# A change to a kernel

A Trainium2 kernel in raw Bass. Each change is traced through the code before it is run; then its result is given, and at the end why.

## The inputs

From the reference program:

~~~python
kernel_name = 'mk_conv_preact_d1_conv_nchw384_946706'
_drawn_inputs = setup_inputs
def setup_inputs(seed: int = 0):
    np.random.seed(seed)
    _w = jnp.asarray
    def _rec_inputs():
        import jax
        import jax.numpy as jnp
        _gk = jax.random.key(seed)
        x = -4.65e-05 + 0.9999 * jax.random.normal(jax.random.fold_in(_gk, 1), (32, 384, 64, 64), jnp.float32)
        return x
    x = _rec_inputs()
    def _L0_conv_setup():
        import jax, jax.numpy as jnp
        from jax import lax
        import numpy as np
        H, W = (64, 64)
        K = 5
        SIGMA = 0.5
        CHAN_PER_POS = 8
        INIT_STRIDE = 16
        BATCH = 32
        def _num_offsets(h, w, s):
            ny = (h - s) // s * 2 + 1
            nx = (w - s) // s * 2 + 1
            return (ny, nx, ny * nx - 1)
        def _displace(x, off_int):
            _, _, _, h, w = x.shape
            def shift_one(xp, dxy):
                dx, dy = (dxy[0], dxy[1])
                ys = jnp.arange(h) - dy
                xs = jnp.arange(w) - dx
                ym = (ys >= 0) & (ys < h)
                xm = (xs >= 0) & (xs < w)
                ysc = jnp.clip(ys, 0, h - 1)
                xsc = jnp.clip(xs, 0, w - 1)
                out = xp[:, :, ysc][:, :, :, xsc]
                return out * (ym[:, None] & xm[None, :]).astype(xp.dtype)
            return jax.vmap(shift_one, in_axes=(1, 0), out_axes=1)(x, off_int)
        key = jax.random.key(seed)
        k1, k2 = jax.random.split(key)
        ny, nx, npos = _num_offsets(H, W, INIT_STRIDE)
        C = npos * CHAN_PER_POS
        x = jax.random.normal(k1, (BATCH, C, H, W), dtype=jnp.float32)
        offs = []
        for ih in range(-(ny // 2), ny // 2 + 1):
            for iw in range(-(nx // 2), nx // 2 + 1):
                if ih == 0 and iw == 0:
                    continue
                offs.append([iw * INIT_STRIDE, ih * INIT_STRIDE])
        offset = jnp.asarray(np.array(offs, dtype=np.float32))
        offset = offset + jax.random.uniform(k2, offset.shape, dtype=jnp.float32, minval=-0.4, maxval=0.4)
        return {'x': x, 'offset': offset}
    _L0_conv_all = _L0_conv_setup()
    _L0_conv_in = {k: v for k, v in _L0_conv_all.items() if k in ('offset', )}
    del _L0_conv_all
    return {
        "x": x,
        "L0_conv_offset": _L0_conv_in["offset"],
    }
def setup_inputs(seed=0):
    import zlib
    import numpy as np
    out = dict(_drawn_inputs(seed))
    spreads = {}
    factors = {}
    for name, (base, spread) in spreads.items():
        noise = np.random.default_rng([zlib.crc32(name.encode()), seed]).standard_normal(out[name].shape)
        drawn = base * np.exp(spread * noise) if base else spread * noise
        out[name] = jnp.asarray(drawn.astype(out[name].dtype))
    for name, factor in factors.items():
        out[name] = (out[name] * factor).astype(out[name].dtype)
    return out
~~~

## The kernel

This version passes the check below.

~~~python
import concourse.bass as bass
from concourse import mybir
from contextlib import ExitStack
F32 = mybir.dt.float32
F16 = mybir.dt.float16
I32 = mybir.dt.int32
ALU = mybir.AluOpType
ACT = mybir.ActivationFunctionType
AX = mybir.AxisListType
BATCH, CH, HW = 32, 384, 64
P = 128
POSITIONS = 48
B = 2
LANES = 4
R = 4
BLOCKS = HW // R
SUPER = 24
NSUPER = CH // SUPER
Q = SUPER // LANES
POS = 3
QP = Q // POS
GROUPS = 2
QG = Q // GROUPS
ROW = R * HW
STEP = Q * ROW
HALF = QG * ROW
CHUNK = HALF // 2
STEPS = BATCH // B
TOTAL = NSUPER * STEPS
SLOTS = 16
QUAD = 4
AHEAD = 10
DRAIN = 3
KINDS = R + 1
TAPS = 5
EPS = 1e-5
ROUND = 12582912.0
FAR = 200.0
def displaced_conv(nc: bass.Bass, x: bass.AP, offset: bass.AP, out: bass.AP):
    def tiled(a):
        return a.rearrange("(m b) (s q a) (h r) w -> m b s (a h) q (r w)", b=B, s=NSUPER, q=Q, a=LANES, r=R)
    x_t, out_t = tiled(x), tiled(out)
    off_row = offset.rearrange("(o p) k -> o (p k)", o=1)
    with ExitStack() as ctx:
        def sb(name, shape, dt=F32):
            return ctx.enter_context(nc.sbuf_tensor(name, shape, dt))
        def sem(name):
            return ctx.enter_context(nc.semaphore(name))
        xin = sb("xin", [P, SLOTS, Q, ROW])
        norm = sb("norm", [P, 2, R, Q * HW])
        norm_hi = sb("norm_hi", [P, 2, R, Q * HW], F16)
        norm_lo = sb("norm_lo", [P, 2, R, Q * HW], F16)
        y = sb("y", [P, 2, POS, R, LANES, 32])
        stats = sb("stats", [P, 4, 2, 2 * GROUPS, 6])
        both = sb("both", [P, 2, QUAD * GROUPS, 3])
        mean_sq = sb("mean_sq", [P, 2, QUAD * GROUPS])
        minus_mean = sb("minus_mean", [P, 2, QUAD * GROUPS])
        inner = sb("inner", [P, 2, QUAD * GROUPS])
        spread = sb("spread", [P, 2, QUAD * GROUPS])
        var = sb("var", [P, 2, QUAD * GROUPS])
        rstd = sb("rstd", [P, 2, QUAD * GROUPS])
        bias = sb("bias", [P, 2, QUAD * GROUPS])
        mhalf = sb("mhalf", [P, QUAD * GROUPS])
        ones = sb("ones", [P, P])
        next_hi = sb("next_hi", [P, POS, R, P], F16)
        next_lo = sb("next_lo", [P, POS, R, P], F16)
        ay_hi = sb("ay_hi", [P, POS, R, P], F16)
        ay_lo = sb("ay_lo", [P, POS, R, P], F16)
        ax = sb("ax", [P, POS, P])
        lane_i = sb("lane_i", [P, 1], I32)
        lane = sb("lane", [P, 1])
        half_lane = sb("half_lane", [P, 1])
        low_a = sb("low_a", [P, 1])
        low = sb("low", [P, 1])
        image = sb("image", [P, 1])
        same = sb("same", [P, B])
        back = sb("back", [P, 1])
        column_i = sb("column_i", [P, P // B, B], I32)
        column = sb("column", [P, P // B, B])
        grid_i = sb("grid_i", [P, KINDS, HW], I32)
        grid = sb("grid", [P, KINDS, HW])
        src_i = sb("src_i", [P, KINDS], I32)
        src = sb("src", [P, KINDS])
        off = sb("off", [P, POSITIONS, 2])
        offc = sb("offc", [P, POSITIONS, 2])
        rnd_a = sb("rnd_a", [P, POSITIONS, 2])
        rnd = sb("rnd", [P, POSITIONS, 2])
        sub = sb("sub", [P, POSITIONS, 2])
        tap = sb("tap", [P, TAPS, POSITIONS * 2])
        tap_sq = sb("tap_sq", [P, TAPS, POSITIONS * 2])
        tap_e = sb("tap_e", [P, TAPS, POSITIONS * 2])
        tap_sum = sb("tap_sum", [P, POSITIONS, 2])
        tap_inv = sb("tap_inv", [P, POSITIONS, 2])
        shift5 = sb("shift5", [P, POSITIONS, KINDS])
        sub5 = sb("sub5", [P, POSITIONS, KINDS])
        inv5 = sb("inv5", [P, POSITIONS, KINDS])
        place5 = sb("place5", [P, POSITIONS, KINDS])
        ok_lo = sb("ok_lo", [P, POSITIONS, KINDS])
        ok_hi = sb("ok_hi", [P, POSITIONS, KINDS])
        valid5 = sb("valid5", [P, POSITIONS, KINDS])
        gain5 = sb("gain5", [P, POSITIONS, KINDS])
        t_int = sb("t_int", [P, POS, KINDS, HW])
        t_full = sb("t_full", [P, POS, KINDS, HW])
        t_isq = sb("t_isq", [P, POS, KINDS, HW])
        t_fsq = sb("t_fsq", [P, POS, KINDS, HW])
        t_exp = sb("t_exp", [P, POS, KINDS, HW])
        t_msk = sb("t_msk", [P, POS, KINDS, HW])
        t_val = sb("t_val", [P, POS, KINDS, HW])
        t_hi = sb("t_hi", [P, POS, R, HW], F16)
        t_lo = sb("t_lo", [P, POS, R, HW], F16)
        yp = ctx.enter_context(nc.psum_tensor("yp", [P, LANES, 512], F32))
        xp = [ctx.enter_context(nc.psum_tensor(f"xp{k}", [P, QP, R, HW], F32)) for k in range(POS)]
        sp_ = ctx.enter_context(nc.psum_tensor("sp_", [P, 512], F32))
        loaded = [sem(f"loaded{i}") for i in range(SLOTS)]
        stored = [sem(f"stored{i}") for i in range(SLOTS)]
        off_loaded = sem("off_loaded")
        bn_done = sem("bn_done")
        stats_ready = sem("stats_ready")
        stat_summed = sem("stat_summed")
        sums_ready = sem("sums_ready")
        small = sem("small")
        coef_ready = sem("coef_ready")
        norm_ready = sem("norm_ready")
        hi0_ready = sem("hi0_ready")
        hi1_ready = sem("hi1_ready")
        lo_ready = sem("lo_ready")
        y_done = sem("y_done")
        y_ready = sem("y_ready")
        x_done = sem("x_done")
        result_ready = sem("result_ready")
        consts = sem("consts")
        filled = sem("filled")
        shifts = sem("shifts")
        prep = sem("prep")
        taps_sq = sem("taps_sq")
        taps_exp = sem("taps_exp")
        dist_ready = sem("dist_ready")
        sq_ready = sem("sq_ready")
        exp_ready = sem("exp_ready")
        made = sem("made")
        t_hi_ready = sem("t_hi_ready")
        t_lo_ready = sem("t_lo_ready")
        next_hi_ready = sem("next_hi_ready")
        next_lo_ready = sem("next_lo_ready")
        mats_ready = sem("mats_ready")
        ax_ready = sem("ax_ready")
        block = ctx.enter_context(nc.Block())
        SMALLS = 6
        MADES = 2
        MATS = 2
        IOTAS = 2 * LANES + 1 + LANES + 2 * 2
        FILLS = 3
        def run(step):
            def superblock(c, head=False, tail=False):
                for s in range(STEPS):
                    step(c, s, head, tail)
            superblock(0, head=True)
            with nc_engine[0].Fori(1, NSUPER - 1) as c:
                superblock(c)
            superblock(NSUPER - 1, tail=True)
        nc_engine = [None]
        @block.sync
        def _(sync):
            sync.dma_start(off[:, :, :], off_row.to_broadcast([P, 2 * POSITIONS])).then_inc(off_loaded, 16)
            def load(c, s):
                for b in range(B):
                    sync.dma_start(xin[b:P:B, s], x_t[s, b, c]).then_inc(loaded[s], 16)
            def store(c, s):
                for b in range(B):
                    sync.dma_start(out_t[s, b, c], xin[b:P:B, s]).then_inc(stored[s], 16)
            def body(c, head=False, tail=False):
                for s in range(STEPS):
                    sync.wait_ge(result_ready, POS * (STEPS * c + s + 2))
                    store(c, s)
                    back_s = (s - DRAIN) % SLOTS
                    if s >= DRAIN and not tail:
                        sync.wait_ge(stored[back_s], 16 * B * (c + 1))
                        load(c + 1, back_s)
                    if s < DRAIN and not head:
                        sync.wait_ge(stored[back_s], 16 * B * c)
                        load(c, back_s)
            for s in range(SLOTS):
                load(0, s)
            body(0, head=True)
            with sync.Fori(1, NSUPER - 1) as c:
                body(c)
            body(NSUPER - 1, tail=True)
            for s in range(SLOTS):
                sync.wait_ge(stored[s], 16 * B * NSUPER)
        @block.gpsimd
        def _(pool):
            nc_engine[0] = pool
            for a in range(LANES):
                rows = slice(32 * a, 32 * a + 32)
                pool.iota(grid_i[rows, 0:R, :], pattern=[[1, R], [-1, R], [-R, BLOCKS]], base=0,
                          channel_multiplier=R // B).then_inc(consts, 1)
                pool.iota(src_i[rows, 0:R], pattern=[[1, R]], base=0, channel_multiplier=R // B).then_inc(consts, 1)
                pool.iota(lane_i[rows], pattern=[[0, 1]], base=0, channel_multiplier=1).then_inc(consts, 1)
            pool.wait_ge(consts, 3 * LANES)
            pool.iota(column_i[:], pattern=[[0, P // B], [1, B]], base=0, channel_multiplier=0).then_inc(consts, 1)
            pool.wait_ge(consts, 3 * LANES + 1)
            for q in range(QP):
                rows = slice(64 * q, 64 * q + 64)
                pool.iota(grid_i[rows, R:KINDS, :], pattern=[[0, 1], [-1, HW]], base=0,
                          channel_multiplier=1).then_inc(consts, 1)
                pool.iota(src_i[rows, R:KINDS], pattern=[[0, 1]], base=0, channel_multiplier=1).then_inc(consts, 1)
            pool.wait_ge(consts, IOTAS)
            pool.memset(mhalf[:, :], -0.5).then_inc(filled, 1)
            pool.memset(ax[:], 0.0).then_inc(filled, 1)
            def distances(c):
                if c is 0:
                    pool.wait_ge(shifts, 1)
                else:
                    pool.wait_ge(mats_ready, MATS * c)
                at = bass.ds(POS * c, POS)
                pool.tensor_tensor(t_int[:], grid[:, None, :, :].to_broadcast([P, POS, KINDS, HW]),
                                   shift5[:, at, :].unsqueeze(3).to_broadcast([P, POS, KINDS, HW]),
                                   ALU.add).then_inc(dist_ready, 1)
                pool.wait_ge(dist_ready, 2 * c + 1)
                pool.tensor_tensor(t_full[:], t_int[:],
                                   sub5[:, at, :].unsqueeze(3).to_broadcast([P, POS, KINDS, HW]),
                                   ALU.add).then_inc(dist_ready, 1)
            def low_matrices(c):
                pool.wait_ge(t_hi_ready, c + 1)
                pool.tensor_tensor(t_lo[:], t_val[:, :, 0:R], t_hi[:], ALU.subtract).then_inc(t_lo_ready, 1)
            def square_means(pair, j):
                pool.wait_ge(bn_done, 2 * GROUPS * 2 * (pair + 1))
                means = stats[:, j].rearrange("p t g s -> p (t g) s")
                pool.tensor_tensor(means[:, :, 0:6:3], means[:, :, 1:6:3], means[:, :, 1:6:3],
                                   ALU.mult).then_inc(stats_ready, 1)
            def coefficients(quad, v):
                mean = both[:, v, :, 1]
                pool.wait_ge(sums_ready, 2 * (quad + 1))
                pool.tensor_tensor(mean_sq[:, v], mean, mean, ALU.mult).then_inc(small, 1)
                pool.tensor_scalar(minus_mean[:, v], mean, -1.0, 0.0, ALU.mult, ALU.add).then_inc(small, 1)
                pool.tensor_scalar(inner[:, v], both[:, v, :, 2], 2.0 / CHUNK, EPS, ALU.mult,
                                   ALU.add).then_inc(small, 1)
                pool.wait_ge(small, SMALLS * quad + 3)
                pool.tensor_tensor(spread[:, v], inner[:, v], both[:, v, :, 0], ALU.add).then_inc(small, 1)
                pool.wait_ge(small, SMALLS * quad + 4)
                pool.tensor_tensor(var[:, v], spread[:, v], mean_sq[:, v], ALU.subtract).then_inc(small, 1)
                pool.wait_ge(small, SMALLS * quad + 5)
                pool.tensor_tensor(rstd[:, v], var[:, v], mhalf[:, :], ALU.pow).then_inc(small, 1)
                pool.wait_ge(small, SMALLS * quad + 6)
                pool.tensor_tensor(bias[:, v], minus_mean[:, v], rstd[:, v], ALU.mult).then_inc(coef_ready, 1)
            def low_part(t, v, g, first=False):
                if g == 0:
                    pool.wait_ge(hi0_ready, t + 1)
                    if not first:
                        pool.wait_ge(y_done, t - 1)
                else:
                    pool.wait_ge(hi1_ready, t + 1)
                    pool.wait_ge(norm_ready, GROUPS * (t + 1))
                cols = slice(QG * HW * g, QG * HW * (g + 1))
                pool.tensor_tensor(norm_lo[:, v, :, cols], norm[:, v, :, cols], norm_hi[:, v, :, cols],
                                   ALU.subtract).then_inc(lo_ready, 1)
            distances(0)
            square_means(0, 0)
            square_means(1, 1)
            coefficients(0, 0)
            low_matrices(0)
            square_means(2, 2)
            square_means(3, 3)
            for g in range(GROUPS):
                low_part(0, 0, g, first=True)
            def step(c, s, head, tail):
                t, quad = STEPS * c + s, QUAD * c + s // QUAD
                more = not (tail and s == STEPS - 1)
                for g in range(GROUPS):
                    if more:
                        low_part(t + 1, (s + 1) % 2, g, first=head and s == 0)
                if s % QUAD == 1 and not (tail and s // QUAD + 1 >= STEPS // QUAD):
                    coefficients(quad + 1, (s // QUAD + 1) % 2)
                if s % 2 == 0 and not (tail and s // 2 + 4 >= STEPS // 2):
                    square_means(STEPS // 2 * c + s // 2 + 4, s // 2 % 4)
                if not tail:
                    if s == 3:
                        distances(c + 1)
                    if s == 8:
                        low_matrices(c + 1)
            run(step)
        @block.vector
        def _(dve):
            nc_engine[0] = dve
            n = [0]
            def own(ins):
                n[0] += 1
                ins.then_inc(prep, 1)
            def settle():
                dve.wait_ge(prep, n[0])
            def tsc(o, i, s1, s2, op0, op1):
                own(nc.vector.tensor_scalar(o, i, s1, s2, op0, op1))
            def shift_and_fraction():
                dve.wait_ge(consts, IOTAS)
                own(nc.vector.tensor_copy(lane[:], lane_i[:]))
                own(nc.vector.tensor_copy(column[:], column_i[:]))
                own(nc.vector.tensor_copy(grid[:], grid_i[:]))
                own(nc.vector.tensor_copy(src[:], src_i[:]))
                settle()
                tsc(half_lane[:], lane[:], 0.5, -0.25, ALU.mult, ALU.add)
                settle()
                tsc(low_a[:], half_lane[:], ROUND, 0.0, ALU.add, ALU.add)
                settle()
                tsc(low[:], low_a[:], -ROUND, 0.0, ALU.add, ALU.add)
                settle()
                own(nc.vector.scalar_tensor_tensor(out=image[:], in0=low[:], scalar=-2.0, in1=lane[:],
                                                   op0=ALU.mult, op1=ALU.add))
                settle()
                own(nc.vector.tensor_copy(same[:, 1:2], image[:]))
                tsc(same[:, 0:1], image[:], -1.0, 1.0, ALU.mult, ALU.add)
                tsc(back[:], image[:], -float(R // B), 0.0, ALU.mult, ALU.add)
                settle()
                nc.vector.tensor_scalar(ones[:].rearrange("p (n b) -> p n b", b=B), column[:], image[:, 0:1],
                                        1.0 / 256, ALU.is_equal, ALU.mult).then_inc(filled, 1)
                tsc(grid[:, 0:R], grid[:, 0:R], back[:, 0:1], 0.0, ALU.add, ALU.add)
                tsc(src[:, 0:R], src[:, 0:R], back[:, 0:1], 0.0, ALU.add, ALU.add)
                dve.wait_ge(off_loaded, 16)
                tsc(offc[:], off[:], FAR, -FAR, ALU.min, ALU.max)
                settle()
                tsc(rnd_a[:], offc[:], ROUND, 0.0, ALU.add, ALU.add)
                settle()
                tsc(rnd[:], rnd_a[:], -ROUND, 0.0, ALU.add, ALU.add)
                settle()
                own(nc.vector.tensor_tensor(sub[:], offc[:], rnd[:], ALU.subtract))
                for kind in range(KINDS):
                    own(nc.vector.tensor_copy(shift5[:, :, kind], rnd[:, :, 1 if kind < R else 0]))
                settle()
                for kind in range(KINDS):
                    own(nc.vector.tensor_copy(sub5[:, :, kind], sub[:, :, 1 if kind < R else 0]))
                for k in range(TAPS):
                    tsc(tap[:, k, :], sub[:].rearrange("p n k -> p (n k)"), float(k - TAPS // 2), 0.0, ALU.add, ALU.add)
                settle()
                nc.vector.engine_nop().then_inc(shifts, 1)
                nc.vector.engine_nop().then_inc(taps_sq, 1)
            def all_gains():
                own(nc.vector.tensor_tensor(place5[:], shift5[:],
                                            src[:, None, :].to_broadcast([P, POSITIONS, KINDS]), ALU.add))
                settle()
                tsc(ok_lo[:], place5[:], 0.0, 0.0, ALU.is_ge, ALU.add)
                tsc(ok_hi[:], place5[:], float(HW - 1), 0.0, ALU.is_le, ALU.add)
                dve.wait_ge(taps_exp, 1)
                own(nc.vector.tensor_reduce(tap_sum[:].rearrange("p n k -> p (n k)"),
                                            tap_e[:].rearrange("p t m -> p m t"), AX.X, ALU.add))
                settle()
                own(nc.vector.reciprocal(tap_inv[:], tap_sum[:]))
                own(nc.vector.tensor_tensor(valid5[:], ok_lo[:], ok_hi[:], ALU.mult))
                settle()
                for kind in range(KINDS):
                    own(nc.vector.tensor_copy(inv5[:, :, kind], tap_inv[:, :, 1 if kind < R else 0]))
                settle()
                own(nc.vector.tensor_tensor(gain5[:], valid5[:], inv5[:], ALU.mult))
                settle()
            def values(c):
                dve.wait_ge(exp_ready, c + 1)
                if c is not 0:
                    dve.wait_ge(ax_ready, QP * c)
                nc.vector.scalar_tensor_tensor(out=t_msk[:].rearrange("p a k w -> p (a k w)"),
                                               in0=t_isq[:].rearrange("p a k w -> p (a k w)"), scalar=4.0,
                                               in1=t_exp[:].rearrange("p a k w -> p (a k w)"),
                                               op0=ALU.is_le, op1=ALU.mult).then_inc(made, 1)
                dve.wait_ge(made, MADES * c + 1)
                nc.vector.tensor_tensor(t_val[:], t_msk[:],
                                        gain5[:, bass.ds(POS * c, POS), :].unsqueeze(3).to_broadcast([P, POS, KINDS, HW]),
                                        ALU.mult).then_inc(made, 1)
            def fill_low(c):
                dve.wait_ge(t_lo_ready, c + 1)
                if c is not 0:
                    dve.wait_ge(mats_ready, MATS * c)
                for b in range(B):
                    nc.vector.tensor_scalar(next_lo[:].rearrange("p n r (m b) -> p (n r m) b", b=B)[:, :, b],
                                            t_lo[:].rearrange("p n r m -> p (n r m)"), same[:, b:b + 1], 0.0,
                                            ALU.mult, ALU.add).then_inc(next_lo_ready, 1)
            def swap_rows(c):
                if c is not 0:
                    dve.wait_ge(y_done, STEPS * c)
                dve.wait_ge(next_lo_ready, B * (c + 1))
                nc.vector.tensor_copy(ay_lo[:], next_lo[:]).then_inc(mats_ready, 1)
                dve.wait_ge(next_hi_ready, B * (c + 1))
                nc.vector.tensor_copy(ay_hi[:], next_hi[:]).then_inc(mats_ready, 1)
            def swap_columns(c):
                if c is 0:
                    dve.wait_ge(filled, FILLS)
                    dve.wait_ge(made, MADES)
                else:
                    dve.wait_ge(x_done, POS * STEPS * c)
                    dve.wait_ge(made, MADES * (c + 1))
                for q in range(QP):
                    rows = slice(64 * q, 64 * q + 64)
                    nc.vector.tensor_copy(ax[rows, :, 64 * q:64 * q + 64], t_val[rows, :, R, :]).then_inc(ax_ready, 1)
            def statistics(c, s, t, g, pair=None):
                if g == 0:
                    dve.wait_ge(loaded[s], 16 * B * (c + 1))
                if pair is not None:
                    dve.wait_ge(stat_summed, pair - 3)
                for h in range(2):
                    nc.vector.bn_stats(stats[:, s // 2 % 4, s % 2, 2 * g + h, :],
                                       xin[:, s, QG * g:QG * (g + 1)].rearrange("p q f -> p (q f)")
                                       [:, CHUNK * h:CHUNK * (h + 1)]).then_inc(bn_done, 1)
            def sums(pair, j):
                n = 2 * GROUPS
                dve.wait_ge(stat_summed, pair + 1)
                nc.vector.tensor_reduce(both[:, j // 2, n * (j % 2):n * (j % 2 + 1)],
                                        sp_[:, 0:n * 12].rearrange("p (n e f) -> p n f e", e=4, f=3),
                                        AX.X, ALU.add).then_inc(sums_ready, 1)
            def high_part(t, v, quad, cv, i, first=False):
                dve.wait_ge(coef_ready, quad + 1)
                if not first:
                    dve.wait_ge(y_done, t - 1)
                    dve.wait_ge(lo_ready, GROUPS * (t - 1))
                col = GROUPS * i + 1
                cols = slice(QG * HW, 2 * QG * HW)
                nc.vector.tensor_scalar(norm_hi[:, v, :, cols].rearrange("p r (q w) -> p q r w", w=HW),
                                        xin[:, t_slot[0], QG:].rearrange("p q (r w) -> p q r w", w=HW),
                                        rstd[:, cv, col:col + 1], bias[:, cv, col:col + 1],
                                        ALU.mult, ALU.add).then_inc(hi1_ready, 1)
            t_slot = [0]
            def add_x(t, s, k):
                dve.wait_ge(x_done, POS * t + k + 1)
                nc.vector.tensor_tensor(xin[:, s, QP * k:QP * (k + 1), :].rearrange("p q f -> p (q f)"),
                                        xp[k][:].rearrange("p q r w -> p (q r w)"),
                                        xin[:, s, QP * k:QP * (k + 1), :].rearrange("p q f -> p (q f)"),
                                        ALU.add).then_inc(result_ready, 1)
            shift_and_fraction()
            for s in range(QUAD):
                for g in range(GROUPS):
                    statistics(0, s, s, g)
            sums(0, 0)
            sums(1, 1)
            all_gains()
            values(0)
            swap_columns(0)
            fill_low(0)
            swap_rows(0)
            for s in range(QUAD, 2 * QUAD):
                for g in range(GROUPS):
                    statistics(0, s, s, g)
            t_slot[0] = 0
            high_part(0, 0, 0, 0, 0, first=True)
            for s in range(2 * QUAD, AHEAD):
                for g in range(GROUPS):
                    statistics(0, s, s, g, pair=4 if g == 0 and s == 2 * QUAD else None)
            sums(2, 2)
            nc.vector.engine_nop().then_inc(result_ready, POS)
            def step(c, s, head, tail):
                t, quad = STEPS * c + s, QUAD * c + s // QUAD
                start = head and s == 0
                far = (s + AHEAD) % STEPS
                c_far = c + (s + AHEAD) // STEPS
                more = not (tail and s + AHEAD >= STEPS)
                s_old = (s - 1) % SLOTS
                if not (tail and s == STEPS - 1):
                    nxt = (s + 1) % STEPS
                    t_slot[0] = nxt
                    high_part(t + 1, nxt % 2, QUAD * c + (s + 1) // QUAD, nxt // QUAD % 2, nxt % QUAD, start)
                if more:
                    statistics(c_far, far, t + AHEAD, 0, STEPS // 2 * c + (s + AHEAD) // 2 if far % 2 == 0 else None)
                if s == STEPS - 1 and not tail:
                    swap_rows(c + 1)
                if not start:
                    add_x(t - 1, s_old, 0)
                if more:
                    statistics(c_far, far, t + AHEAD, 1)
                if not start:
                    add_x(t - 1, s_old, 1)
                    add_x(t - 1, s_old, 2)
                if s == 0 and not head:
                    swap_columns(c)
                if s % 2 == 0 and not (tail and s // 2 + 3 >= STEPS // 2):
                    sums(STEPS // 2 * c + s // 2 + 3, (s // 2 + 3) % 4)
                if not tail:
                    if s == 6:
                        values(c + 1)
                    if s == 10:
                        fill_low(c + 1)
            run(step)
            for k in range(POS):
                add_x(TOTAL - 1, STEPS - 1, k)
        @block.scalar
        def _(act):
            nc_engine[0] = act
            act.wait_ge(taps_sq, 1)
            nc.scalar.activation(tap_sq[:], tap[:], ACT.Square).then_inc(taps_sq, 1)
            act.wait_ge(taps_sq, 2)
            nc.scalar.activation(tap_e[:], tap_sq[:], ACT.Exp, scale=-2.0).then_inc(taps_exp, 1)
            def squares(c):
                act.wait_ge(dist_ready, 2 * c + 2)
                nc.scalar.activation(t_isq[:], t_int[:], ACT.Square).then_inc(sq_ready, 1)
                nc.scalar.activation(t_fsq[:], t_full[:], ACT.Square).then_inc(sq_ready, 1)
                act.wait_ge(sq_ready, 2 * c + 2)
                nc.scalar.activation(t_exp[:], t_fsq[:], ACT.Exp, scale=-2.0).then_inc(exp_ready, 1)
            def high_matrices(c):
                act.wait_ge(made, MADES * (c + 1))
                nc.scalar.activation(t_hi[:], t_val[:, :, 0:R], ACT.Copy).then_inc(t_hi_ready, 1)
            def fill_high(c, part):
                if part == 0:
                    act.wait_ge(t_hi_ready, c + 1)
                    if c is not 0:
                        act.wait_ge(mats_ready, MATS * c)
                nc.scalar.activation(next_hi[:].rearrange("p n r (m b) -> p (n r m) b", b=B)[:, :, part],
                                     t_hi[:].rearrange("p n r m -> p (n r m)"), ACT.Identity,
                                     scale=same[:, part:part + 1]).then_inc(next_hi_ready, 1)
            def normalise(t, s, quad, g, first):
                if g == 0:
                    act.wait_ge(coef_ready, quad + 1)
                    if not first:
                        act.wait_ge(lo_ready, GROUPS * (t - 1))
                cv, col = s // QUAD % 2, GROUPS * (s % QUAD) + g
                cols = slice(QG * HW * g, QG * HW * (g + 1))
                nc.scalar.activation(norm[:, s % 2, :, cols].rearrange("p r (q w) -> p q r w", w=HW),
                                     xin[:, s, QG * g:QG * (g + 1)].rearrange("p q (r w) -> p q r w", w=HW),
                                     ACT.Identity, bias=bias[:, cv, col:col + 1],
                                     scale=rstd[:, cv, col:col + 1]).then_inc(norm_ready, 1)
            def high_part(t, s, first):
                act.wait_ge(norm_ready, GROUPS * t + 1)
                if not first:
                    act.wait_ge(y_done, t - 1)
                cols = slice(0, QG * HW)
                nc.scalar.activation(norm_hi[:, s % 2, :, cols], norm[:, s % 2, :, cols],
                                     ACT.Copy).then_inc(hi0_ready, 1)
            def copy_y(t, v, first):
                act.wait_ge(y_done, t + 1)
                if not first:
                    act.wait_ge(x_done, POS * (t - 1))
                nc.scalar.activation(y[:, v].rearrange("p k r a m -> p a (k r) m"),
                                     yp[:, :, 0:POS * P].rearrange("p a (n m) -> p a n m", m=32),
                                     ACT.Copy).then_inc(y_ready, 1)
            squares(0)
            high_matrices(0)
            act.wait_ge(filled, FILLS)
            for part in range(B):
                fill_high(0, part)
            normalise(0, 0, 0, 0, True)
            high_part(0, 0, True)
            normalise(0, 0, 0, 1, True)
            def step(c, s, head, tail):
                t = STEPS * c + s
                start = head and s == 0
                nxt = (s + 1) % STEPS
                q_next = QUAD * c + (s + 1) // QUAD
                if not (tail and s == STEPS - 1):
                    normalise(t + 1, nxt, q_next, 0, start)
                    high_part(t + 1, nxt, start)
                    normalise(t + 1, nxt, q_next, 1, start)
                copy_y(t, s % 2, head and s <= 1)
                if not tail:
                    if s == 4:
                        squares(c + 1)
                    if s == 7:
                        high_matrices(c + 1)
                    if 9 <= s < 9 + B:
                        fill_high(c + 1, s - 9)
            run(step)
        @block.tensor
        def _(pe):
            def sum_stats(pair, j, first=False):
                pe.wait_ge(stats_ready, pair + 1)
                if not first:
                    pe.wait_ge(sums_ready, pair)
                nc.tensor.matmul(sp_[:, 0:2 * GROUPS * 12], ones[:, :],
                                 stats[:, bass.ds(j, 1)].rearrange("p v t g s -> p (v t g s)"),
                                 start=True, stop=True).then_inc(stat_summed, 1)
            def y_products(t, v, first=False):
                pe.wait_ge(lo_ready, GROUPS * (t + 1))
                if not first:
                    pe.wait_ge(y_ready, t)
                for k in range(POS):
                    pairs = [(w, m, r) for r in range(R)
                             for w, m in ((norm_hi, ay_hi), (norm_hi, ay_lo), (norm_lo, ay_hi))]
                    for n, (w, m, r) in enumerate(pairs):
                        for a in range(LANES):
                            rows = slice(32 * a, 32 * a + 32)
                            last = nc.tensor.matmul(yp[:, a, P * k:P * (k + 1)], w[rows, v, r, P * k:P * (k + 1)],
                                                    m[rows, k, r, :], start=(n == 0), stop=(n == len(pairs) - 1))
                last.then_inc(y_done, 1)
            def x_products(t, v):
                pe.wait_ge(y_ready, t + 1)
                for k in range(POS):
                    pe.wait_ge(result_ready, POS * t + k + 1)
                    for r in range(R):
                        last = nc.tensor.matmul(xp[k][:, :, r, :], y[:, v, k, r].rearrange("p a m -> p (a m)"), ax[:, k],
                                                start=True, stop=True)
                    last.then_inc(x_done, 1)
            def two_steps(c, i, j, first=False, more=True):
                t = STEPS * c + 2 * i
                pe.wait_ge(mats_ready, MATS * (c + 1))
                y_products(t, 0, first)
                if not first:
                    x_products(t - 1, 1)
                y_products(t + 1, 1)
                if more:
                    sum_stats(STEPS // 2 * c + i + 4, j)
                pe.wait_ge(ax_ready, QP * (c + 1))
                x_products(t, 0)
            pe.wait_ge(filled, FILLS)
            sum_stats(0, 0, first=True)
            for j in range(1, 4):
                sum_stats(j, j)
            two_steps(0, 0, 0, first=True)
            with pe.Fori(1, 4) as j:
                two_steps(0, j, j)
            with pe.Fori(0, 4) as j:
                two_steps(0, j + 4, j)
            with pe.Fori(1, NSUPER - 1) as c:
                with pe.Fori(0, 2) as h:
                    with pe.Fori(0, 4) as j:
                        two_steps(c, 4 * h + j, j)
            with pe.Fori(0, 4) as j:
                two_steps(NSUPER - 1, j, j)
            with pe.Fori(0, 4) as j:
                two_steps(NSUPER - 1, j + 4, j, more=False)
            x_products(TOTAL - 1, 1)
_INS = ["x", "L0_conv_offset"]
def kernel(**inputs):
    import numpy as _np
    import concourse.bacc as _bacc
    from concourse import mybir as _mybir
    from concourse.bass_utils import run_bass_kernel_spmd as _run
    nc = _bacc.Bacc("TRN2", target_bir_lowering=False, num_devices=1)
    arrays, args = {}, []
    for name in _INS:
        a = _np.ascontiguousarray(inputs[name])
        arrays[f"in_{name}_dram"] = a
        args.append(nc.dram_tensor(f"in_{name}_dram", a.shape, _mybir.dt.from_np(a.dtype), kind="ExternalInput").ap())
    args.append(nc.dram_tensor("out_dram", (BATCH, CH, HW, HW), F32, kind="ExternalOutput").ap())
    displaced_conv(nc, *args)
    r = _run(nc, [arrays], core_ids=[0])
    return r.results[0]["out_dram"]
~~~

## The check

Each version is built for the chip and then run in the instruction-level simulator with its race detector on. The run must end, and the outputs must be finite and agree with the reference within bounds. A version can fail by a data race, a semaphore race, a deadlock, NaN or inf, wrong values, a read of memory that it has not written, or a refusal by the build. The simulator fills memory that was never written with NaN and refuses most reads of bytes that still belong to an earlier tile. The race detector takes semaphore waits and drains, with what follows from them, as order. Queue order serves between TensorE's matmuls and transposes, except in the row-tile case below; on another engine it does not order a compute instruction's write after an earlier compute instruction's read, whatever the distance. It also counts as data races, when nothing orders them, two engines on one PSUM bank and 32-partition quadrant, reads included; two matmuls from different row tiles of one tiling mode into one bank and quadrant; and two Pool instructions in which different Q7 cores both read or both write the same 16 partitions, the cores being counted from each operand's start partition. A wait on an engine's compute instruction covers its earlier compute instructions. Most reads of SBUF or PSUM bytes last written under another tensor's name are refused, padding included.

## Change 1, to the kernel above

~~~diff
--- before.py
+++ after.py
@@ -66,7 +66,7 @@
         next_lo = sb("next_lo", [P, POS, R, P], F16)
         ay_hi = sb("ay_hi", [P, POS, R, P], F16)
         ay_lo = sb("ay_lo", [P, POS, R, P], F16)
-        ax = sb("ax", [P, POS, P])
+        ax = sb("ax", [P, POS, HW])
         lane_i = sb("lane_i", [P, 1], I32)
         lane = sb("lane", [P, 1])
         half_lane = sb("half_lane", [P, 1])
@@ -109,8 +109,7 @@
         t_hi = sb("t_hi", [P, POS, R, HW], F16)
         t_lo = sb("t_lo", [P, POS, R, HW], F16)
         yp = ctx.enter_context(nc.psum_tensor("yp", [P, LANES, 512], F32))
-        xp = [ctx.enter_context(nc.psum_tensor(f"xp{k}", [P, QP, R, HW], F32)) for k in range(POS)]
-        sp_ = ctx.enter_context(nc.psum_tensor("sp_", [P, 512], F32))
+        xp = ctx.enter_context(nc.psum_tensor("xp", [P, 4, 2, R * HW], F32))
         loaded = [sem(f"loaded{i}") for i in range(SLOTS)]
         stored = [sem(f"stored{i}") for i in range(SLOTS)]
         off_loaded = sem("off_loaded")
@@ -149,7 +148,8 @@
         MADES = 2
         MATS = 2
         IOTAS = 2 * LANES + 1 + LANES + 2 * 2
-        FILLS = 3
+        FILLS = 2
+        ADDS = 2
         def run(step):
             def superblock(c, head=False, tail=False):
                 for s in range(STEPS):
@@ -170,7 +170,7 @@
                     sync.dma_start(out_t[s, b, c], xin[b:P:B, s]).then_inc(stored[s], 16)
             def body(c, head=False, tail=False):
                 for s in range(STEPS):
-                    sync.wait_ge(result_ready, POS * (STEPS * c + s + 2))
+                    sync.wait_ge(result_ready, ADDS * (STEPS * c + s + 2))
                     store(c, s)
                     back_s = (s - DRAIN) % SLOTS
                     if s >= DRAIN and not tail:
@@ -206,7 +206,6 @@
                 pool.iota(src_i[rows, R:KINDS], pattern=[[0, 1]], base=0, channel_multiplier=1).then_inc(consts, 1)
             pool.wait_ge(consts, IOTAS)
             pool.memset(mhalf[:, :], -0.5).then_inc(filled, 1)
-            pool.memset(ax[:], 0.0).then_inc(filled, 1)
             def distances(c):
                 if c is 0:
                     pool.wait_ge(shifts, 1)
@@ -353,7 +352,7 @@
             def values(c):
                 dve.wait_ge(exp_ready, c + 1)
                 if c is not 0:
-                    dve.wait_ge(ax_ready, QP * c)
+                    dve.wait_ge(ax_ready, c)
                 nc.vector.scalar_tensor_tensor(out=t_msk[:].rearrange("p a k w -> p (a k w)"),
                                                in0=t_isq[:].rearrange("p a k w -> p (a k w)"), scalar=4.0,
                                                in1=t_exp[:].rearrange("p a k w -> p (a k w)"),
@@ -378,15 +377,10 @@
                 dve.wait_ge(next_hi_ready, B * (c + 1))
                 nc.vector.tensor_copy(ay_hi[:], next_hi[:]).then_inc(mats_ready, 1)
             def swap_columns(c):
-                if c is 0:
-                    dve.wait_ge(filled, FILLS)
-                    dve.wait_ge(made, MADES)
-                else:
-                    dve.wait_ge(x_done, POS * STEPS * c)
-                    dve.wait_ge(made, MADES * (c + 1))
-                for q in range(QP):
-                    rows = slice(64 * q, 64 * q + 64)
-                    nc.vector.tensor_copy(ax[rows, :, 64 * q:64 * q + 64], t_val[rows, :, R, :]).then_inc(ax_ready, 1)
+                dve.wait_ge(made, MADES * (c + 1))
+                if c is not 0:
+                    dve.wait_ge(x_done, ADDS * STEPS * c)
+                nc.vector.tensor_copy(ax[:], t_val[:, :, R, :]).then_inc(ax_ready, 1)
             def statistics(c, s, t, g, pair=None):
                 if g == 0:
                     dve.wait_ge(loaded[s], 16 * B * (c + 1))
@@ -400,7 +394,7 @@
                 n = 2 * GROUPS
                 dve.wait_ge(stat_summed, pair + 1)
                 nc.vector.tensor_reduce(both[:, j // 2, n * (j % 2):n * (j % 2 + 1)],
-                                        sp_[:, 0:n * 12].rearrange("p (n e f) -> p n f e", e=4, f=3),
+                                        xp[:, 3, 1, 0:n * 12].rearrange("p (n e f) -> p n f e", e=4, f=3),
                                         AX.X, ALU.add).then_inc(sums_ready, 1)
             def high_part(t, v, quad, cv, i, first=False):
                 dve.wait_ge(coef_ready, quad + 1)
@@ -414,12 +408,14 @@
                                         rstd[:, cv, col:col + 1], bias[:, cv, col:col + 1],
                                         ALU.mult, ALU.add).then_inc(hi1_ready, 1)
             t_slot = [0]
-            def add_x(t, s, k):
-                dve.wait_ge(x_done, POS * t + k + 1)
-                nc.vector.tensor_tensor(xin[:, s, QP * k:QP * (k + 1), :].rearrange("p q f -> p (q f)"),
-                                        xp[k][:].rearrange("p q r w -> p (q r w)"),
-                                        xin[:, s, QP * k:QP * (k + 1), :].rearrange("p q f -> p (q f)"),
-                                        ALU.add).then_inc(result_ready, 1)
+            def add_x(t, s, part):
+                dve.wait_ge(x_done, ADDS * t + part + 1)
+                if part == 0:
+                    at = xin[:, s, 0:4, :].rearrange("p (k h) f -> p h k f", h=QP)
+                    nc.vector.tensor_tensor(at, xp[:, 0:2], at, ALU.add).then_inc(result_ready, 1)
+                else:
+                    at = xin[:, s, 4:6, :]
+                    nc.vector.tensor_tensor(at, xp[:, 2:4, 0], at, ALU.add).then_inc(result_ready, 1)
             shift_and_fraction()
             for s in range(QUAD):
                 for g in range(GROUPS):
@@ -440,7 +436,8 @@
                 for g in range(GROUPS):
                     statistics(0, s, s, g, pair=4 if g == 0 and s == 2 * QUAD else None)
             sums(2, 2)
-            nc.vector.engine_nop().then_inc(result_ready, POS)
+            sums(3, 3)
+            nc.vector.engine_nop().then_inc(result_ready, ADDS)
             def step(c, s, head, tail):
                 t, quad = STEPS * c + s, QUAD * c + s // QUAD
                 start = head and s == 0
@@ -456,25 +453,24 @@
                     statistics(c_far, far, t + AHEAD, 0, STEPS // 2 * c + (s + AHEAD) // 2 if far % 2 == 0 else None)
                 if s == STEPS - 1 and not tail:
                     swap_rows(c + 1)
+                if s % 2 == 1 and not (tail and s // 2 + 4 >= STEPS // 2):
+                    sums(STEPS // 2 * c + s // 2 + 4, s // 2 % 4)
                 if not start:
                     add_x(t - 1, s_old, 0)
                 if more:
                     statistics(c_far, far, t + AHEAD, 1)
                 if not start:
                     add_x(t - 1, s_old, 1)
-                    add_x(t - 1, s_old, 2)
                 if s == 0 and not head:
                     swap_columns(c)
-                if s % 2 == 0 and not (tail and s // 2 + 3 >= STEPS // 2):
-                    sums(STEPS // 2 * c + s // 2 + 3, (s // 2 + 3) % 4)
                 if not tail:
                     if s == 6:
                         values(c + 1)
                     if s == 10:
                         fill_low(c + 1)
             run(step)
-            for k in range(POS):
-                add_x(TOTAL - 1, STEPS - 1, k)
+            for part in range(ADDS):
+                add_x(TOTAL - 1, STEPS - 1, part)
         @block.scalar
         def _(act):
             nc_engine[0] = act
@@ -520,7 +516,7 @@
             def copy_y(t, v, first):
                 act.wait_ge(y_done, t + 1)
                 if not first:
-                    act.wait_ge(x_done, POS * (t - 1))
+                    act.wait_ge(x_done, ADDS * (t - 1))
                 nc.scalar.activation(y[:, v].rearrange("p k r a m -> p a (k r) m"),
                                      yp[:, :, 0:POS * P].rearrange("p a (n m) -> p a n m", m=32),
                                      ACT.Copy).then_inc(y_ready, 1)
@@ -552,11 +548,13 @@
             run(step)
         @block.tensor
         def _(pe):
-            def sum_stats(pair, j, first=False):
+            def sum_stats(pair, j, t=None):
                 pe.wait_ge(stats_ready, pair + 1)
-                if not first:
+                if t is not None:
+                    pe.wait_ge(result_ready, ADDS * (t + 1))
+                if pair is not 0:
                     pe.wait_ge(sums_ready, pair)
-                nc.tensor.matmul(sp_[:, 0:2 * GROUPS * 12], ones[:, :],
+                nc.tensor.matmul(xp[:, 3, 1, 0:2 * GROUPS * 12], ones[:, :],
                                  stats[:, bass.ds(j, 1)].rearrange("p v t g s -> p (v t g s)"),
                                  start=True, stop=True).then_inc(stat_summed, 1)
             def y_products(t, v, first=False):
@@ -572,27 +570,36 @@
                             last = nc.tensor.matmul(yp[:, a, P * k:P * (k + 1)], w[rows, v, r, P * k:P * (k + 1)],
                                                     m[rows, k, r, :], start=(n == 0), stop=(n == len(pairs) - 1))
                 last.then_inc(y_done, 1)
-            def x_products(t, v):
+            def x_products(t, v, pair=None):
                 pe.wait_ge(y_ready, t + 1)
+                pe.wait_ge(result_ready, ADDS * t + 1)
                 for k in range(POS):
-                    pe.wait_ge(result_ready, POS * t + k + 1)
+                    if k == 2:
+                        pe.wait_ge(result_ready, ADDS * (t + 1))
+                        if pair is not None:
+                            pe.wait_ge(sums_ready, pair + 1)
                     for r in range(R):
-                        last = nc.tensor.matmul(xp[k][:, :, r, :], y[:, v, k, r].rearrange("p a m -> p (a m)"), ax[:, k],
-                                                start=True, stop=True)
-                    last.then_inc(x_done, 1)
+                        for h in range(2):
+                            rows = slice(64 * h, 64 * h + 64)
+                            last = nc.tensor.matmul(xp[:, 2 * (k // 2) + h, k % 2, HW * r:HW * (r + 1)],
+                                                    y[rows, v, k, r].rearrange("p a m -> p (a m)"), ax[rows, k],
+                                                    start=True, stop=True)
+                    if k > 0:
+                        last.then_inc(x_done, 1)
             def two_steps(c, i, j, first=False, more=True):
                 t = STEPS * c + 2 * i
+                pair = STEPS // 2 * c + i + 4 if more else None
                 pe.wait_ge(mats_ready, MATS * (c + 1))
                 y_products(t, 0, first)
                 if not first:
                     x_products(t - 1, 1)
                 y_products(t + 1, 1)
                 if more:
-                    sum_stats(STEPS // 2 * c + i + 4, j)
-                pe.wait_ge(ax_ready, QP * (c + 1))
-                x_products(t, 0)
+                    sum_stats(pair, j, t)
+                pe.wait_ge(ax_ready, c + 1)
+                x_products(t, 0, pair)
             pe.wait_ge(filled, FILLS)
-            sum_stats(0, 0, first=True)
+            sum_stats(0, 0)
             for j in range(1, 4):
                 sum_stats(j, j)
             two_steps(0, 0, 0, first=True)
~~~

### Trace

1. The hunks, in order.
- `ax` shrinks from `[P, POS, P]` to `[P, POS, HW]`.
- `xp0..2` and `sp_` become one PSUM tensor `xp [P, 4, 2, 256]`.
- `FILLS` goes 3 to 2, and `ADDS = 2` is new.
- The sync wait on `result_ready` counts by `ADDS`.
- The Pool `memset(ax)` goes.
- `values` waits `ax_ready` at `c`; `swap_columns` becomes one copy.
- `sums` reads `xp[:, 3, 1, 0:48]`.
- `add_x` has two parts.
- The prologue gains `sums(3, 3)`; the nop adds 2; `sums` moves to odd steps, ahead of `add_x`.
- `copy_y` counts `x_done` by 2.
- `sum_stats` writes bank 3 and gains a `result_ready` wait; `x_products` uses 64-row tiles and gains waits; `two_steps` passes `pair`.

2. PSUM space. `yp` is 4 x 2 KiB; `xp` is 4 x 2 x 256 x 4 B = 8 KiB per partition. That is 8 banks, all used. `xp[:, b]` is exactly 2 KiB, so its second index is the bank. Each product output (64 fp32) and the statistics output (48 fp32) stays in one bank.

3. Arithmetic of the products. Before, `ax` was block diagonal: rows 64q fed columns 64q. Now tile `h` contracts rows 64h..64h+63 with `ax[rows, k]` of 64 columns, the same nonzero block. It lands in bank `2*(k//2)+h`, half `k%2`. Is the regrouping in `add_x` right? Part 0 views `xin` channels 0..3 as `(k h)` with h=2, shape `[P, h, k, 256]`, and `xp[:, 0:2]` is `[P, bank h, half k, 256]`: they match. Part 1 takes channels 4, 5 against banks 2, 3, half 0, which is k=2. One PSUM input and one SBUF input, with at most three free dims, is legal on the Vector engine.

4. Row tiles. Tile h=0 writes banks 0 and 2, and h=1 writes banks 1 and 3, so two row tiles never share a bank. `sum_stats` uses all 128 rows into bank 3, where only h=1 of the 64-row mode also writes, and waits on Vector work lie between them in both directions (step 6). The Trainium skill's PSUM page says a `first_mm` matmul clears the bank's bits and not its data. Every product here is a single `start=True` matmul, so k=0 results survive k=1 in the same bank.

5. Banks 0 to 2 against the Vector engine. `result_ready` starts at 2 from the nop, and `add_x(t, part)` brings it to 2t+3+part. `x_products(t)` waits 2t+1, meaning `add_x(t-1, 0)` is done, before banks 0, 1. It waits 2t+2, meaning `add_x(t-1, 1)`, before banks 2, 3. At t=0 these are 1 and 2, met by the nop. At t=511 they are 1023 and 1024; the preceding adds reach 1024. `x_done` rises after k=1 and k=2, so part p waits 2t+p+1. The k=1 increment also covers k=0: the Trainium skill's TensorE page says matmuls complete in program order.

6. Bank 3, now shared by statistics and products. Could `sum_stats` write while `add_x` reads? In `two_steps` with even t it waits `result_ready` 2(t+1), which is `add_x(t-1, 1)`, the last user of k=2 products. Could product k=2 of step t overwrite or collide with `sums(pair)`? It waits `sums_ready` at pair+1. The next `x_products(t+1, 1)` writes bank 3 after 2(t+2), `add_x(t, 1)`, while `sums(pair)` is already past. In the prologue, `sum_stats(1..3)` wait `sums_ready` 1..3. `sum_stats(4, 0, 0)` waits `sums_ready` 4 and `result_ready` 2, both after `sums(3)`. No unordered pair on the bank remains.

7. Does that make a cycle? Vector step t+1 (s odd) runs `sums(8c+s//2+4)` before `add_x(t, 0)`, and with i=s//2 this is the pair that `two_steps` summed. First trip: PE does y(0), y(1), `sum_stats(4)`, products k=0, 1, then waits `sums_ready` 5. Vector step 0 has no add; step 1 runs `high_part(2)` needing `y_done` 1 and `lo_ready` 2, then `sums(4)`. That needs `stat_summed` 5, and PE has issued it. Pool's `square_means(4)` is in its step 0, with bn data from steps 8, 9 in the prologue. All are reachable.

8. The superblock edge, s=15: `swap_rows(c+1)` waits `y_done` 16(c+1) ahead of `sums(8c+11)`. PE issues y(16c+15) before `sum_stats` and before the wait for `sums`, so `y_done` arrives. The other inputs, `next_lo` and `next_hi`, come from steps 9 and 10. At s=0, `swap_columns` waits `x_done` 32c: x(16c-1) runs in `two_steps(c, 0)` after y(16c), which needs only `mats_ready` from s=15. It closes.

9. Tail counts: `sums` runs at s=1, 3, 5, 7 for pairs 124..127; PE's first tail loop gives the same, and `more=False` omits the rest. The total is 128 on both sides. Prologue pairs 0..3 now match four `sums` calls.

10. Do earlier `sums` harm `both`? At s=1 pair 4 overwrites `both[:, 0, 0:4]`, read by `coefficients(0)`. Vector already waited `coef_ready` 1. Pair 6 at s=5 overwrites half 1, and `high_part(4)` at s=3 waited `coef_ready` 2. In general quad q's reader is waited for before step 4q. `coefficients(1)` at s=1 needs `sums_ready` 4, given by the prologue; later ones need pair 2q+3, summed at step 4q-1.

11. Removed memset. `ax` is now entirely written by `tensor_copy(ax[:], t_val[:, :, R, :])`, same shape, before PE passes `ax_ready` c+1. `filled` now counts `mhalf` and `ones`: 2. Pool's read of `mhalf` still has order: PE waits `filled`, then `stat_summed`, `sums_ready`, Pool. `values(c+1)` waits `ax_ready` c+1, the one increment of `swap_columns(c)`; the overwrite of `ax` follows all old reads through `x_done`.

12. Remaining counts. Sync at step T waits 2(T+2), after `add_x(T, 1)`. `copy_y(t)` waits 2(t-1), products through t-2, the last readers of `y[v]`. Each of these semaphores has one incrementing engine, apart from `filled`, which is waited at its full total.

13. Weighing: the riskiest new access is the statistics matmul into bank 3 beside the k=2 products. It is closed by `pe.wait_ge(result_ready, ADDS * (t + 1))` on one side and `pe.wait_ge(sums_ready, pair + 1)` on the other. No fault was found, so the version should pass.

Verdict before the run: it passes the check (chance of passing: 88 in 100).

### Result

The version passed the check. It also gave the right result on a Trainium2 chip.

## Why change 1 passed

A near version failed with a data race:

~~~text
PsumBankConflict: PSUM bank conflict (core 0): PE WRITE(xp0) and the earlier PE WRITE(xp0) both use PSUM bank 4, partitions 0-31, and nothing orders them: the earlier instruction is PE instruction #300 and engine PE is only synchronized with PE instructions through #148. PSUM collision: two Tensor Engine matmuls from different row tiles (stationary operands at SBUF partitions 0 and 64, tiling mode 64x128) write the same PSUM bank quadrant (partitions 0-127 and 0-127) without ordering. The PE array runs different row tiles of one tiling mode concurrently; on trn2 this is NRT error 1004 (PSUM_COLLISION) at 4 or more fp32 columns per matmul and silently wrong sums at 1-2 columns.
[cut]
~~~

From that version to this one (the hunks that bear on the fault; 10 others are left out):

~~~diff
--- before.py
+++ after.py
@@ -110,6 +110,5 @@
         t_lo = sb("t_lo", [P, POS, R, HW], F16)
         yp = ctx.enter_context(nc.psum_tensor("yp", [P, LANES, 512], F32))
-        xp = [ctx.enter_context(nc.psum_tensor(f"xp{k}", [P, QP, R, HW], F32)) for k in range(POS)]
-        sp_ = ctx.enter_context(nc.psum_tensor("sp_", [P, 512], F32))
+        xp = ctx.enter_context(nc.psum_tensor("xp", [P, 4, 2, R * HW], F32))
         loaded = [sem(f"loaded{i}") for i in range(SLOTS)]
         stored = [sem(f"stored{i}") for i in range(SLOTS)]
@@ -545,9 +549,11 @@
         @block.tensor
         def _(pe):
-            def sum_stats(pair, j, first=False):
+            def sum_stats(pair, j, t=None):
                 pe.wait_ge(stats_ready, pair + 1)
-                if not first:
+                if t is not None:
+                    pe.wait_ge(result_ready, ADDS * (t + 1))
+                if pair is not 0:
                     pe.wait_ge(sums_ready, pair)
-                nc.tensor.matmul(sp_[:, 0:2 * GROUPS * 12], ones[:, :],
+                nc.tensor.matmul(xp[:, 3, 1, 0:2 * GROUPS * 12], ones[:, :],
                                  stats[:, bass.ds(j, 1)].rearrange("p v t g s -> p (v t g s)"),
                                  start=True, stop=True).then_inc(stat_summed, 1)
@@ -565,20 +571,23 @@
                                                     m[rows, k, r, :], start=(n == 0), stop=(n == len(pairs) - 1))
                 last.then_inc(y_done, 1)
-            def x_products(t, v):
+            def x_products(t, v, pair=None):
                 pe.wait_ge(y_ready, t + 1)
+                pe.wait_ge(result_ready, ADDS * t + 1)
                 for k in range(POS):
-                    if k < 2:
-                        pe.wait_ge(result_ready, POS * t + k + 2)
+                    if k == 2:
+                        pe.wait_ge(result_ready, ADDS * (t + 1))
+                        if pair is not None:
+                            pe.wait_ge(sums_ready, pair + 1)
                     for r in range(R):
-                        for half in range(2):
-                            q = 2 * k + half
-                            rows = slice(64 * half, 64 * half + 64)
-                            last = nc.tensor.matmul(xp[q % POS][:, q // POS, r, :],
+                        for h in range(2):
+                            rows = slice(64 * h, 64 * h + 64)
+                            last = nc.tensor.matmul(xp[:, 2 * (k // 2) + h, k % 2, HW * r:HW * (r + 1)],
                                                     y[rows, v, k, r].rearrange("p a m -> p (a m)"), ax[rows, k],
                                                     start=True, stop=True)
-                            if r == R - 1 and q >= POS:
-                                last.then_inc(x_done, 1)
+                    if k > 0:
+                        last.then_inc(x_done, 1)
             def two_steps(c, i, j, first=False, more=True):
                 t = STEPS * c + 2 * i
+                pair = STEPS // 2 * c + i + 4 if more else None
                 pe.wait_ge(mats_ready, MATS * (c + 1))
                 y_products(t, 0, first)
@@ -587,9 +596,9 @@
                 y_products(t + 1, 1)
                 if more:
-                    sum_stats(STEPS // 2 * c + i + 4, j)
+                    sum_stats(pair, j, t)
                 pe.wait_ge(ax_ready, c + 1)
-                x_products(t, 0)
+                x_products(t, 0, pair)
             pe.wait_ge(filled, FILLS)
-            sum_stats(0, 0, first=True)
+            sum_stats(0, 0)
             for j in range(1, 4):
                 sum_stats(j, j)
~~~

It could most easily have broken in the split of each product into two 64-row tiles. The rule is in the check's text, the message and the Trainium skill's PSUM page: two row tiles of one tiling mode must not write one bank and quadrant unordered.

`xp[:, 2 * (k // 2) + h, k % 2, ...]` keeps them apart. Tile h=0 writes only `xp` banks 0 and 2, and h=1 only 1 and 3, so `k` changes the half or the bank pair, never the tile.

The near version used `xp[q % POS][:, q // POS, r, :]` with `q = 2 * k + half`. There q=0 (rows 0-63) and q=3 (rows 64-127) both land in `xp0`. Its waits on `result_ready` follow adds of earlier results and order nothing between these two products. The message names `xp0`, bank 4 and SBUF partitions 0 and 64; likely that pair.

Moving the statistics into bank 3 is the second risk. It is held by `pe.wait_ge(result_ready, ADDS * (t + 1))` before the matmul and `pe.wait_ge(sums_ready, pair + 1)` before k=2.

The trace in hindsight. Step 4 decided it; steps 5 and 6 closed the Vector side.

Step 5 is false in "At t=511 these are 1023 and 1024; the preceding adds reach 1024": `TOTAL` is 16 × 16 = 256, so the last t is 255, the waits are 511 and 512, and `add_x(254, 1)` brings 512.

Step 8 is false in "which needs only mats_ready from s=15": y(16c) also waits `lo_ready` 32c+2, fed by that step's `high_part`, and x(16c-1) waits `result_ready` 32c, reached by that step's `add_x`. All are issued before Vector's s=0 wait, so the closure stands.

The run settles the deadlock doubt of steps 7 and 8, and the chip run the values.

To carry over. When a full-height matmul is split into row tiles, list for each PSUM bank and quadrant which row tiles write it, and give each bank and quadrant a single row tile of one tiling mode unless a wait or an explicit drain lies between; waits on a consumer of earlier results do not order two tiles of the same step.
